# A change to a kernel

A Trainium2 kernel in Tile for eight cores. Each change is traced through the code before it is run; then its result is given, and at the end why.

## The inputs

From the reference program:

~~~python
kernel_name = 'mk_conv_attn_hybrid_d2_conv_nchw128_f0c822'
~~~

The reference program's inputs, by name, type and shape, before any split over the cores:

~~~text
x: bfloat16 [8, 128, 48, 48]
L0_conv_Wq: bfloat16 [128, 128]
L0_conv_bq: bfloat16 [128]
L0_conv_Wk: bfloat16 [128, 128]
L0_conv_bk: bfloat16 [128]
L0_conv_Wv: bfloat16 [128, 128]
L0_conv_bv: bfloat16 [128]
L0_conv_se_w1: bfloat16 [8, 128]
L0_conv_se_w2: bfloat16 [128, 8]
L0_conv_gamma: bfloat16 [1]
L1_ffn_router_w: bfloat16 [128, 8]
L1_ffn_router_b: bfloat16 [8]
L1_ffn_expert_w: bfloat16 [8, 128, 128]
L1_ffn_expert_b: bfloat16 [8, 128]
~~~

## The kernel

This version passes the check below.

~~~python
from contextlib import ExitStack
from concourse import mybir, bass, masks
F32 = mybir.dt.float32
BF = mybir.dt.bfloat16
U32 = mybir.dt.uint32
ALU = mybir.AluOpType
ACT = mybir.ActivationFunctionType
N = 2304
C = 128
NB = N // 128
E = 8
L1_CHUNKS = [3] * 6
L2_CHUNKS = [3, 3, 3, 2, 2, 2, 2, 1]
MAXB = 3
LOOKAHEAD = 2
def input_shard_spec():
    return {"x": (("core_a", "core_b", "hbm"), None, None, None)}
def spans(sizes):
    res, s = [], 0
    for n in sizes:
        res.append((s, n))
        s += n
    return res
def kernel(tc, ins, outs):
    nc = tc.nc
    out = outs[0]
    with ExitStack() as st:
        const = st.enter_context(tc.sbuf_pool(name="const", bufs=1))
        small = st.enter_context(tc.sbuf_pool(name="small", bufs=4))
        work = st.enter_context(tc.sbuf_pool(name="work", bufs=3))
        ywpool = st.enter_context(tc.sbuf_pool(name="yw", bufs=7))
        ppool = st.enter_context(tc.sbuf_pool(name="pp", bufs=8))
        ps_s = st.enter_context(tc.psum_pool(name="ps_s", bufs=3))
        ps_av = st.enter_context(tc.psum_pool(name="ps_av", bufs=2))
        ps_m = st.enter_context(tc.psum_pool(name="ps_m", bufs=3))
        def misc(shape, dt=F32):
            return ps_m.tile(shape, dt, name="misc", tag="misc")
        def load(name, shape, src, eng=None, dt=BF):
            tl = const.tile(shape, dt, name=name)
            (eng or nc.sync).dma_start(out=tl[:], in_=src)
            return tl
        x_sb = const.tile([C, N], BF, name="x_sb")
        xv = ins["x"].rearrange("b c h w -> (b c) (h w)")
        for k in range(6):
            nc.sync.dma_start(out=x_sb[:, k * 384:(k + 1) * 384], in_=xv[:, k * 384:(k + 1) * 384])
        warm = const.tile([C, 1], F32, name="warm")
        nc.vector.memset(warm[:], 0.0)
        nc.scalar.activation(warm[:], warm[:], ACT.Exp)
        blank = const.tile([C, 512], BF, name="blank")
        nc.vector.memset(blank[:], 0.0)
        def keep_warm(n, cols):
            wp = misc([C, 512])
            for _ in range(n):
                nc.tensor.matmul(wp[:, 0:cols], lhsT=blank[:, 0:128], rhs=blank[:, 0:cols], start=True, stop=True)
        wq = load("wq", [C, C], ins["L0_conv_Wq"][:, :])
        wk = load("wk", [C, C], ins["L0_conv_Wk"][:, :])
        bq = load("bq", [C, 1], ins["L0_conv_bq"][:].unsqueeze(1))
        wv = load("wv", [C, C], ins["L0_conv_Wv"][:, :])
        gam = load("gam", [C, 1], ins["L0_conv_gamma"][:].unsqueeze(0).to_broadcast([C, 1]))
        bv = load("bv", [C, 1], ins["L0_conv_bv"][:].unsqueeze(1))
        w1 = load("w1", [8, C], ins["L0_conv_se_w1"][:, :])
        w2 = load("w2", [C, 8], ins["L0_conv_se_w2"][:, :])
        rw = load("rw", [C, E], ins["L1_ffn_router_w"][:, :])
        rb = load("rb", [C, E], ins["L1_ffn_router_b"][:].unsqueeze(0).to_broadcast([C, E]))
        we = load("we", [C, E, C], ins["L1_ffn_expert_w"][:, :, :].rearrange("e d c -> d e c"))
        eb = const.tile([C, C], BF, name="eb")
        nc.gpsimd.memset(eb[:], 0.0)
        nc.sync.dma_start(out=eb[0:E, :], in_=ins["L1_ffn_expert_b"][:, :])
        gTs = const.tile([C, 3, 384], BF, name="gTs")
        gmat = const.tile([C, C], F32, name="gmat")
        nc.gpsimd.memset(gmat[:], 1.0 / 6.0)
        g3 = gmat[:].rearrange("p (q r) -> p q r", r=4)
        nc.gpsimd.affine_select(out=g3, in_=g3, pattern=[[-4, 32], [0, 4]], compare_op=ALU.is_ge, fill=0.0,
                                base=0, channel_multiplier=1)
        nc.gpsimd.affine_select(out=g3, in_=g3, pattern=[[4, 32], [0, 4]], compare_op=ALU.is_ge, fill=0.0,
                                base=3, channel_multiplier=-1)
        gmat2 = const.tile([C, C], F32, name="gmat2")
        nc.gpsimd.tensor_scalar(gmat2[:], gmat[:], 1.0 / 1536.0, None, op0=ALU.mult)
        epsc = const.tile([C, 3], F32, name="epsc")
        nc.gpsimd.memset(epsc[:], 0.0)
        nc.gpsimd.memset(epsc[:, 1:2], 1.5e-5)
        mhalf = const.tile([C, MAXB], F32, name="mhalf")
        nc.gpsimd.memset(mhalf[:], -0.5)
        ident = const.tile([C, C], BF, name="ident")
        masks.make_identity(nc, ident[:])
        identf = const.tile([C, C], F32, name="identf")
        nc.gpsimd.tensor_copy(identf[:], ident[:])
        iota8 = const.tile([C, E], U32, name="iota8")
        nc.gpsimd.iota(iota8[:], pattern=[[1, E]], base=0, channel_multiplier=0)
        v = const.tile([C, NB, 130], BF, name="v")
        nc.gpsimd.memset(v[:, :, 128:129], 1.0)
        s = const.tile([C, NB, 130], BF, name="s")
        nc.gpsimd.memset(s[:, :, 128:129], 1.0)
        stats = const.tile([C, 4, 6], F32, name="stats")
        for q, k in enumerate((0, 1, 4, 5)):
            nc.vector.bn_stats(stats[:, q, :], x_sb[:, k * 384:(k + 1) * 384])
        asum = const.tile([C, 2, 3], F32, name="asum")
        scrap = const.tile([C, 4, 384], BF, name="scrap")
        for q, k in enumerate((2, 3)):
            xs = x_sb[:, k * 384:(k + 1) * 384]
            nc.scalar.activation(scrap[:, 2 * q, :], xs, ACT.Identity, accum_out=asum[:, q, 0:1])
            nc.scalar.activation(scrap[:, 2 * q + 1, :], xs, ACT.Square, accum_out=asum[:, q, 1:2])
            nc.vector.tensor_scalar_mul(asum[:, q, 2:3], asum[:, q, 0:1], -1.0)
        mv = const.tile([C, 3], F32, name="mv")
        nc.vector.bn_aggr(mv[:, 0:2], stats[:].rearrange("p a b -> p (a b)"))
        nc.vector.scalar_tensor_tensor(mv[:, 1:2], mv[:, 0:1], mv[:, 0:1], mv[:, 1:2], op0=ALU.mult, op1=ALU.add)
        nc.vector.tensor_scalar_mul(mv[:, 2:3], mv[:, 0:1], -1.0)
        gps = misc([C, 3])
        def group_stats():
            nc.tensor.matmul(gps[:], lhsT=gmat[:], rhs=epsc[:], start=True, stop=False)
            for q in range(2):
                nc.tensor.matmul(gps[:], lhsT=gmat2[:], rhs=asum[:, q, :], start=False, stop=False)
            nc.tensor.matmul(gps[:], lhsT=gmat[:], rhs=mv[:], start=False, stop=True)
        aps = misc([C, C])
        at = const.tile([C, C], BF, name="at")
        ab = const.tile([C, 1], F32, name="ab")
        wvt = const.tile([C, C], BF, name="wvt")
        gst = const.tile([C, 3], F32, name="gst")
        ve = const.tile([C, 1], F32, name="ve")
        rstd = const.tile([C, 1], F32, name="rstd")
        xn = const.tile([C, N], BF, name="xn")
        def xn_chunk(k):
            sl = slice(k * 384, (k + 1) * 384)
            nc.vector.tensor_scalar(xn[:, sl], x_sb[:, sl], gst[:, 0:1], rstd[:, 0:1],
                                    op0=ALU.subtract, op1=ALU.mult)
        def fold_weights():
            nc.tensor.matmul(aps[:], lhsT=wq[:], rhs=wk[:], start=True, stop=True)
            nc.scalar.copy(at[:], aps[:])
            abps = misc([C, 1])
            nc.tensor.matmul(abps[:], lhsT=wk[:], rhs=bq[:], start=True, stop=True)
            nc.scalar.copy(ab[:], abps[:])
        def fold_values():
            wvps = misc([C, C], BF)
            nc.tensor.transpose(wvps[:], wv[:], ident[:])
            nc.vector.tensor_scalar_mul(wvt[:], wvps[:], gam[:, 0:1])
        g = const.tile([C, N], BF, name="g")
        def g_chunk(k):
            sl = slice(k * 384, (k + 1) * 384)
            gp = misc([C, 384])
            nc.tensor.matmul(gp[:], lhsT=at[:], rhs=xn[:, sl], start=True, stop=True)
            if k == 0:
                nc.scalar.activation(g[:, sl], gp[:], ACT.Identity, bias=ab[:, 0:1])
            else:
                nc.vector.tensor_scalar_add(g[:, sl], gp[:], ab[:, 0:1])
        def v_chunk(k):
            vp = misc([C, 3, C])
            for b in range(3):
                j = k * 3 + b
                nc.tensor.matmul(vp[:, b, :], lhsT=xn[:, j * 128:(j + 1) * 128], rhs=wvt[:], start=True, stop=True)
            nc.vector.tensor_copy(v[:, k * 3:(k + 1) * 3, 0:128], vp[:])
        xr = const.tile([C, N], F32, name="xr")
        xrt = const.tile([C, NB, C], F32, name="xrt")
        w1t = const.tile([C, 8], F32, name="w1t")
        w2t = const.tile([8, C], F32, name="w2t")
        ym = const.tile([C, 1], F32, name="ym")
        h1 = const.tile([8, 1], F32, name="h1")
        yr = const.tile([C, 1], F32, name="yr")
        alpha = const.tile([C, 1], F32, name="alpha")
        beta = const.tile([C, 1], F32, name="beta")
        def se_weights():
            w1ps = misc([C, 8], BF)
            nc.tensor.transpose(w1ps[:], w1[:], ident[0:8, 0:8])
            nc.vector.tensor_copy(w1t[:], w1ps[:])
            w2ps = misc([8, C], BF)
            nc.tensor.transpose(w2ps[:], w2[:], ident[:])
            nc.vector.tensor_copy(w2t[:], w2ps[:])
            nc.vector.tensor_add(ym[:], asum[:, 0, 0:1], asum[:, 1, 0:1])
            nc.vector.tensor_scalar(ym[:], ym[:], 1.0 / 2304.0, gst[:, 0:1], op0=ALU.mult, op1=ALU.subtract)
            nc.vector.scalar_tensor_tensor(ym[:], mv[:, 0:1], 2.0 / 3.0, ym[:], op0=ALU.mult, op1=ALU.add)
            nc.vector.tensor_mul(ym[:], ym[:], rstd[:])
        def se_hidden():
            h1p = misc([8, 1])
            nc.tensor.matmul(h1p[:], lhsT=w1t[:], rhs=ym[:], start=True, stop=True)
            nc.vector.tensor_scalar_max(h1[:], h1p[:], 0.0)
        def se_gate():
            h2p = misc([C, 1])
            nc.tensor.matmul(h2p[:], lhsT=w2t[:], rhs=h1[:], start=True, stop=True)
            ysig = const.tile([C, 1], F32, name="ysig")
            nc.scalar.activation(ysig[:], h2p[:], ACT.Tanh, scale=0.5)
            nc.vector.tensor_scalar(ysig[:], ysig[:], 0.5, 0.5, op0=ALU.mult, op1=ALU.add)
            nc.vector.tensor_mul(yr[:], ysig[:], rstd[:])
            nc.vector.tensor_scalar_add(alpha[:], yr[:], 1.0)
            gbv = const.tile([C, 1], F32, name="gbv")
            nc.vector.tensor_mul(gbv[:], gam[:], bv[:])
            nc.vector.scalar_tensor_tensor(beta[:], yr[:], gst[:, 2:3], gbv[:], op0=ALU.mult, op1=ALU.add)
            for k in range(6):
                sl = slice(k * 384, (k + 1) * 384)
                nc.gpsimd.tensor_scalar(xr[:, sl], x_sb[:, sl], alpha[:, 0:1], beta[:, 0:1],
                                        op0=ALU.mult, op1=ALU.add)
            nc.gpsimd.tensor_scalar(we[:], we[:], 0.5, None, op0=ALU.mult)
            nc.gpsimd.tensor_scalar(eb[0:E, :], eb[0:E, :], 0.5, None, op0=ALU.mult)
        def xr_chunk(k):
            xp = misc([C, 3, C])
            for b in range(3):
                j = k * 3 + b
                nc.tensor.transpose(xp[:, b, :], xr[:, j * 128:(j + 1) * 128], identf[:])
            nc.vector.tensor_copy(xrt[:, k * 3:(k + 1) * 3, :], xp[:])
        def norm_rows(src, b0, nb):
            mvb = small.tile([C, MAXB, 2], F32, name="mvb", tag="mvb")
            for b in range(nb):
                s6 = small.tile([C, 6], F32, name="s6", tag="s6")
                nc.vector.bn_stats(s6[:], src[:, b0 + b, :])
                nc.vector.bn_aggr(mvb[:, b, :], s6[:])
            ve_ = small.tile([C, MAXB], F32, name="ve_", tag="ve_")
            nc.vector.tensor_scalar_add(ve_[:, 0:nb], mvb[:, 0:nb, 1], 1e-5)
            rs = small.tile([C, MAXB], F32, name="rs", tag="rs")
            nc.gpsimd.tensor_tensor(rs[:, 0:nb], ve_[:, 0:nb], mhalf[:, 0:nb], op=ALU.pow)
            return mvb, rs
        t = const.tile([C, NB, C], F32, name="t")
        sT = const.tile([C, N], BF, name="sT")
        t2 = const.tile([C, NB, C], F32, name="t2")
        every = const.tile([C, 8, N], BF, name="every")
        rlall = const.tile([C, NB], F32, name="rlall")
        varall = const.tile([C, NB], F32, name="varall")
        nc.gpsimd.memset(gTs[:], 0.0)
        ones = const.tile([C, 1], BF, name="ones")
        nc.gpsimd.memset(ones[:], 1.0)
        seen = const.tile([1, 8], F32, name="seen")
        mine = const.tile([1, 1], F32, name="mine")
        def pick_experts(hT, gates, nb):
            lp = misc([C, MAXB, E])
            for b in range(nb):
                nc.tensor.matmul(lp[:, b, :], lhsT=hT[:, b * 128:(b + 1) * 128], rhs=rw[:], start=True, stop=True)
            lg = small.tile([C, MAXB, E], F32, name="lg", tag="lg")
            nc.vector.tensor_add(lg[:, 0:nb], lp[:, 0:nb], rb[:].unsqueeze(1).to_broadcast([C, nb, E]))
            top = small.tile([C, MAXB, 8], F32, name="top", tag="top")
            idx = small.tile([C, MAXB, 8], U32, name="idx", tag="idx")
            for b in range(nb):
                nc.vector.max(top[:, b, :], lg[:, b, :])
            dd = small.tile([C, MAXB], F32, name="dd", tag="dd")
            nc.vector.tensor_sub(dd[:, 0:nb], top[:, 0:nb, 0], top[:, 0:nb, 1])
            th = small.tile([C, 2 * MAXB], F32, name="th", tag="th")
            nc.scalar.activation(th[:, 0:nb], dd[:, 0:nb], ACT.Tanh, scale=0.5)
            nc.scalar.activation(th[:, nb:2 * nb], dd[:, 0:nb], ACT.Tanh, scale=-0.5)
            for b in range(nb):
                nc.vector.max_index(idx[:, b, :], top[:, b, :], lg[:, b, :])
            eq = small.tile([C, 2 * MAXB, E], F32, name="eq", tag="eq")
            eqv = eq[:, 0:2 * nb]
            nc.vector.tensor_tensor(eqv.rearrange("p (r b) e -> p r b e", r=2),
                                    iota8[:].unsqueeze(1).unsqueeze(1).to_broadcast([C, 2, nb, E]),
                                    idx[:, 0:nb, 0:2].rearrange("p b r -> p r b").unsqueeze(3).to_broadcast([C, 2, nb, E]),
                                    op=ALU.is_equal)
            nc.vector.scalar_tensor_tensor(eqv, th[:, 0:2 * nb].unsqueeze(2).to_broadcast([C, 2 * nb, E]), 1.0, eqv,
                                           op0=ALU.add, op1=ALU.mult)
            g32 = small.tile([C, MAXB, E], F32, name="g32", tag="g32")
            nc.vector.tensor_add(g32[:, 0:nb], eq[:, 0:nb], eq[:, nb:2 * nb])
            nc.vector.tensor_copy(gates[:, 0:nb], g32[:, 0:nb])
            return g32
        def gather_to_out(cc, recv, part, sl):
            inc = cc.remote_dma_broadcast_einops(every[:, :, sl], part, remote_sem=recv, repeat="R p f -> S p R f")
            cc.wait_inc(recv, inc, acquire=[every[:, :, sl]])
            nc.sync.dma_start(out=out.rearrange("r c h w -> c r (h w)")[:, :, sl], in_=every[:, :, sl])
        def guard_count():
            ok = const.tile([C, NB], F32, name="ok")
            okb = const.tile([C, NB], BF, name="okb")
            nc.vector.tensor_scalar(ok[:], rlall[:], 1e-25, None, op0=ALU.is_ge)
            nc.vector.scalar_tensor_tensor(ok[:], rlall[:], 1e25, ok[:], op0=ALU.is_le, op1=ALU.mult)
            nc.vector.scalar_tensor_tensor(okb[:], varall[:], 2e-5, ok[:], op0=ALU.is_ge, op1=ALU.mult)
            fl = misc([1, NB])
            nc.tensor.matmul(fl[:], lhsT=ones[:], rhs=okb[:], start=True, stop=True)
            nc.vector.reduce_sum(mine[:], fl[:], axis=mybir.AxisListType.X)
        def guard_share():
            recv = cc.sems[len(L2_CHUNKS)]
            inc = cc.remote_dma_broadcast_einops(seen[:].unsqueeze(2), mine[:], remote_sem=recv,
                                                 repeat="R p f -> S p R f")
            cc.wait_inc(recv, inc, acquire=[seen[:]])
        def guard_flag():
            tot = const.tile([1, 1], F32, name="tot")
            nc.vector.reduce_sum(tot[:], seen[:], axis=mybir.AxisListType.X)
            bad = const.tile([1, 1], mybir.dt.int32, name="bad")
            nc.vector.tensor_scalar(bad[:], tot[:], 8.0 * N - 0.5, None, op0=ALU.is_lt)
            state["bad"] = bad
        def recompute():
            def attend(ib, queries, keys, vals):
                row, prow = xr, x_sb
                for k in range(6):
                    sp = ps_s.tile([C, 512], F32, name="sp", tag="sp")
                    nc.tensor.matmul(sp[:, 0:384], lhsT=queries[:, bass.ds(ib * 128, 128)], rhs=keys[:, k * 384:(k + 1) * 384],
                                     start=True, stop=True)
                    nc.vector.tensor_copy(row[:, k * 384:(k + 1) * 384], sp[:, 0:384])
                neg = small.tile([C, 1], F32, name="neg", tag="neg")
                nc.vector.reduce_max(neg[:], row[:], axis=mybir.AxisListType.X)
                nc.vector.tensor_scalar_mul(neg[:], neg[:], -1.0)
                nc.scalar.activation(prow[:], row[:], ACT.Exp, bias=neg[:, 0:1])
                av = ps_av.tile([C, MAXB, 129], F32, name="av", tag="av")
                for k in range(6):
                    tp = misc([C, 384], BF)
                    for b in range(3):
                        j = k * 3 + b
                        nc.tensor.transpose(tp[:, b * 128:(b + 1) * 128], prow[:, j * 128:(j + 1) * 128], ident[:])
                    pt = ppool.tile([C, 512], BF, name="p", tag="p")
                    nc.vector.tensor_copy(pt[:, 0:384], tp[:])
                    for b in range(3):
                        j = k * 3 + b
                        nc.tensor.matmul(av[:, 0, :], lhsT=pt[:, b * 128:(b + 1) * 128], rhs=vals[:, j, 0:129],
                                         start=(j == 0), stop=(j == NB - 1))
                rl = small.tile([C, MAXB], F32, name="rl", tag="rl")
                nc.vector.reciprocal(rl[:, 0:1], av[:, 0, 128:129])
                return av, rl
            def normed_transpose(src, dst, dst_t):
                mvb, rs = norm_rows(src, 0, 1)
                nc.vector.tensor_scalar(dst, src[:, 0, :], mvb[:, 0, 0:1], rs[:, 0:1], op0=ALU.subtract, op1=ALU.mult)
                tp = misc([C, 384], BF)
                nc.tensor.transpose(tp[:, 0:128], dst, ident[:])
                nc.vector.tensor_copy(dst_t, tp[:, 0:128])
            tb = const.tile([C, 1, C], F32, name="tb")
            sb = const.tile([C, C], BF, name="sb")
            with tc.For_i(0, NB) as ib:
                av, rl = attend(ib, g, xn, v)
                nc.vector.scalar_tensor_tensor(tb[:, 0, :], av[:, 0, 0:128], rl[:, 0:1],
                                               xrt[:, bass.ds(ib, 1), :].rearrange("p a c -> p (a c)"),
                                               op0=ALU.mult, op1=ALU.add)
                nc.vector.tensor_copy(t[:, bass.ds(ib, 1), :], tb[:])
                normed_transpose(tb, sb[:], sT[:, bass.ds(ib * 128, 128)])
                nc.vector.tensor_copy(s[:, bass.ds(ib, 1), 0:128], sb[:].unsqueeze(1))
            with tc.For_i(0, NB) as ib:
                av, rl = attend(ib, sT, sT, s)
                nc.vector.scalar_tensor_tensor(tb[:, 0, :], av[:, 0, 0:128], rl[:, 0:1],
                                               t[:, bass.ds(ib, 1), :].rearrange("p a c -> p (a c)"),
                                               op0=ALU.mult, op1=ALU.add)
                hT = work.tile([C, 384], BF, name="hT", tag="hT")
                normed_transpose(tb, sb[:], hT[:, 0:128])
                gates = small.tile([C, MAXB, E], BF, name="gates", tag="gates")
                g32 = pick_experts(hT, gates, 1)
                gtp = misc([E, 384], BF)
                nc.tensor.transpose(gtp[:, 0:128], gates[:, 0, :], ident[:])
                gT = gTs[:, 0, :]
                nc.scalar.copy(gT[0:E, 0:128], gtp[:, 0:128])
                yw = ywpool.tile([C, E, C], BF, name="yw", tag="yw")
                zb = work.tile([C, MAXB, C], BF, name="z", tag="z")
                nc.vector.tensor_copy(zb[:, 0, :], tb[:, 0, :])
                for q in range(2):
                    gated(yw, hT, g32, 0, q, False)
                op = misc([C, MAXB, C])
                nc.tensor.matmul(op[:, 0, :], lhsT=eb[:], rhs=gT[:, 0:128], start=True, stop=False)
                nc.tensor.matmul(op[:, 0, :], lhsT=zb[:, 0, :], rhs=ident[:], start=False, stop=False)
                for e in range(E):
                    nc.tensor.matmul(op[:, 0, :], lhsT=yw[:, e, :], rhs=ident[:], start=False, stop=(e == E - 1))
                nc.scalar.copy(g[:, bass.ds(ib * 128, 128)], op[:, 0, :])
            with tc.collective(replica_groups=[list(range(8))], shared_outs=[every[:]], sems=1) as cc2:
                gather_to_out(cc2, cc2.sems[0], g[:], slice(0, N))
        clock = [0]
        items = []
        drained = []
        state = {}
        class item:
            def __init__(self, f, cost, base, after=(), held=False):
                self.f, self.cost, self.base, self.after, self.held, self.out = f, cost, base, after, held, None
                items.append(self)
            def ready(self):
                if any(dep.out is None for dep, _ in self.after):
                    return float("inf")
                return max([self.base] + [dep.out + d for dep, d in self.after])
            def emit(self):
                items.remove(self)
                self.out = max(clock[0], self.ready())
                self.f()
                clock[0] += self.cost
        def fill(room, quiet):
            while room > 0:
                able = [(it.ready(), n, it) for n, it in enumerate(items) if not (quiet and it.held)]
                if not able or min(able)[0] > clock[0]:
                    return
                it = min(able)[2]
                it.emit()
                room -= it.cost
        def post1(k, b0, nb, av):
            rl = rlall[:, b0:b0 + nb]
            nc.vector.reciprocal(rl, av[:, 0:nb, 128])
            for b in range(nb):
                nc.vector.scalar_tensor_tensor(t[:, b0 + b, :], av[:, b, 0:128], rl[:, b:b + 1], xrt[:, b0 + b, :],
                                               op0=ALU.mult, op1=ALU.add)
            mvb, rs = norm_rows(t, b0, nb)
            nc.gpsimd.tensor_copy(varall[:, b0:b0 + nb], mvb[:, 0:nb, 1])
            for b in range(nb):
                nc.vector.tensor_scalar(s[:, b0 + b, 0:128], t[:, b0 + b, :], mvb[:, b, 0:1], rs[:, b:b + 1],
                                        op0=ALU.subtract, op1=ALU.mult)
            def transposes():
                tp = misc([C, 384], BF)
                for b in range(nb):
                    nc.tensor.transpose(tp[:, b * 128:(b + 1) * 128], s[:, b0 + b, 0:128], ident[:])
                nc.vector.tensor_copy(sT[:, b0 * 128:(b0 + nb) * 128], tp[:, 0:nb * 128])
            item(transposes, 200, clock[0] + (4300 if b0 + nb == NB else 5400))
        def gated(yw, hT, g32, b, q, on_act):
            spare = drained and b % 2 == 0
            yp = ps_s.tile([C, 4, C], F32, name="sp", tag="sp") if spare else misc([C, 4, C])
            nc.tensor.matmul(yp[:].rearrange("p e c -> p (e c)"), lhsT=hT[:, b * 128:(b + 1) * 128],
                             rhs=we[:, q * 4:(q + 1) * 4, :].rearrange("p e c -> p (e c)"), start=True, stop=True)
            if on_act:
                for e in range(4):
                    nc.scalar.activation(yw[:, q * 4 + e, :], yp[:, e, :], ACT.Copy,
                                         scale=g32[:, b, q * 4 + e:q * 4 + e + 1])
            else:
                nc.vector.tensor_tensor(yw[:, q * 4:(q + 1) * 4, :], yp[:],
                                        g32[:, b, q * 4:(q + 1) * 4].unsqueeze(2).to_broadcast([C, 4, C]),
                                        op=ALU.mult)
        def post2(k, b0, nb, av):
            W = nb * 128
            tail = len(L2_CHUNKS) - 1 - k
            on_pe = (nb - 1,) if tail >= 3 else (0, 1, 2)
            rl = small.tile([C, MAXB], F32, name="rl", tag="rl")
            nc.vector.reciprocal(rl[:, 0:nb], av[:, 0:nb, 128])
            for b in range(nb):
                nc.vector.scalar_tensor_tensor(t2[:, b0 + b, :], av[:, b, 0:128], rl[:, b:b + 1], t[:, b0 + b, :],
                                               op0=ALU.mult, op1=ALU.add)
            mvb, rs = norm_rows(t2, b0, nb)
            hn = work.tile([C, MAXB, C], BF, name="hn", tag="hn")
            hT = work.tile([C, 384], BF, name="hT", tag="hT")
            gates = small.tile([C, MAXB, E], BF, name="gates", tag="gates")
            gT = gTs[:, k % 3, :]
            oT = work.tile([C, 384], BF, name="oT", tag="oT")
            z = work.tile([C, MAXB, C], BF, name="z", tag="z")
            yws = [ywpool.tile([C, E, C], BF, name="yw", tag="yw") for _ in range(nb)]
            st = {}
            for b in range(nb):
                nc.vector.tensor_scalar(hn[:, b, :], t2[:, b0 + b, :], mvb[:, b, 0:1], rs[:, b:b + 1],
                                        op0=ALU.subtract, op1=ALU.mult)
            def transposes():
                hp = misc([C, 384], BF)
                for b in range(nb):
                    nc.tensor.transpose(hp[:, b * 128:(b + 1) * 128], hn[:, b, :], ident[:])
                nc.scalar.copy(hT[:, 0:W], hp[:, 0:W])
                for b in range(nb):
                    if b in on_pe:
                        nc.gpsimd.tensor_copy(z[:, b, :], t2[:, b0 + b, :])
            def router():
                st["g32"] = pick_experts(hT, gates, nb)
            def gate_t():
                gtp = misc([E, 384], BF)
                for b in range(nb):
                    nc.tensor.transpose(gtp[:, b * 128:(b + 1) * 128], gates[:, b, :], ident[:])
                nc.scalar.copy(gT[0:E, 0:W], gtp[:, 0:W])
            def expert(b, q):
                return lambda: gated(yws[b], hT, st["g32"], b, q, tail <= 1 and q == 1)
            def total(b):
                def f():
                    yw = yws[b]
                    nc.gpsimd.tensor_add(yw[:, 0:4], yw[:, 0:4], yw[:, 4:8])
                    nc.gpsimd.tensor_add(yw[:, 0:2], yw[:, 0:2], yw[:, 2:4])
                    nc.gpsimd.tensor_add(yw[:, 0], yw[:, 0], yw[:, 1])
                    nc.gpsimd.tensor_add(z[:, b, :], yw[:, 0], t2[:, b0 + b, :])
                return f
            def finish():
                op = misc([C, MAXB, C])
                mms = [(op[:, 0:nb, :].rearrange("p b c -> p (b c)"), eb[:], gT[:, 0:W])]
                for b in range(nb):
                    mms.append((op[:, b, :], z[:, b, :], ident[:]))
                    if b in on_pe:
                        mms += [(op[:, b, :], yws[b][:, e, :], ident[:]) for e in range(E)]
                for n, (o, lhsT, rhs) in enumerate(mms):
                    nc.tensor.matmul(o, lhsT=lhsT, rhs=rhs, start=(n == 0), stop=(n == len(mms) - 1))
                nc.scalar.copy(oT[:, 0:W], op[:, 0:nb, :].rearrange("p b c -> p (b c)"))
                gather_to_out(cc, cc.sems[k], oT[:, 0:W], slice(b0 * 128, (b0 + nb) * 128))
            tr = item(transposes, 66 * nb, clock[0] + 2000 + 1000 * nb)
            ro = item(router, 20 * nb, 0, [(tr, 950)])
            gt = item(gate_t, 66 * nb, 0, [(ro, 4500 if tail else 2400)])
            prev, gap = ro, 2300 + 100 * nb
            after = [(gt, 700)]
            for b in range(nb):
                for q in range(2):
                    prev, gap = item(expert(b, q), 262, 0, [(prev, gap)], held=tail > 1), 700
                if b not in on_pe:
                    after.append((item(total(b), 0, 0, [(prev, 700)]), 2700))
            after.append((prev, 1300))
            item(finish, 66 * nb + 528 * len([b for b in range(nb) if b in on_pe]) + 66 * nb, 0, after)
        steps = []
        for layer, chunks in ((1, L1_CHUNKS), (2, L2_CHUNKS)):
            for k, (b0, nb) in enumerate(spans(chunks)):
                per = (3, 2, 1)[nb - 1]
                steps += [(layer, k, b0, nb, range(j, j + per)) for j in range(0, NB, per)]
        ptiles = {}
        avs = {}
        def scores(i):
            layer, k, b0, nb, js = steps[i]
            W = nb * 128
            keys, queries = (xn, g) if layer == 1 else (sT, sT)
            sp = ps_s.tile([C, 512], F32, name="sp", tag="sp")
            for n, j in enumerate(js):
                nc.tensor.matmul(sp[:, n * W:(n + 1) * W], lhsT=keys[:, j * 128:(j + 1) * 128],
                                 rhs=queries[:, b0 * 128:b0 * 128 + W], start=True, stop=True)
            W *= len(js)
            p = ppool.tile([C, 512], BF, name="p", tag="p")
            nc.scalar.activation(p[:, 0:W], sp[:, 0:W], ACT.Exp, bias=(0.0 if layer == 1 else -128.0))
            ptiles[i] = p
        def accumulate(i):
            layer, k, b0, nb, js = steps[i]
            if js[0] == 0:
                avs[layer, k] = ps_av.tile([C, MAXB, 129], F32, name="av", tag="av")
            av = avs[layer, k]
            p = ptiles.pop(i)
            vals = v if layer == 1 else s
            for n, j in enumerate(js):
                for b in range(nb):
                    q = n * nb + b
                    nc.tensor.matmul(av[:, b, :], lhsT=p[:, q * 128:(q + 1) * 128], rhs=vals[:, j, 0:129],
                                     start=(j == 0 and b == 0), stop=(j == NB - 1 and b == nb - 1))
        def step_cost(i):
            return 132 * steps[i][3] * len(steps[i][4])
        total = len(steps)
        with (tc.collective(replica_groups=[list(range(8))], shared_outs=[every[:], seen[:]],
                            sems=len(L2_CHUNKS) + 1) as cc,
              tc.manual_schedule(engines={mybir.EngineType.PE})):
            keep_warm(11, 512)
            group_stats()
            nc.vector.tensor_scalar(ve[:], gps[:, 0:1], gps[:, 2:3], gps[:, 1:2], op0=ALU.mult, op1=ALU.add)
            nc.vector.tensor_copy(gst[:], gps[:])
            nc.gpsimd.tensor_tensor(rstd[:], ve[:], mhalf[:, 0:1], op=ALU.pow)
            fold_weights()
            fold_values()
            keep_warm(6, 128)
            xn_chunk(0)
            g_chunk(0)
            v_chunk(0)
            xn_chunk(1)
            scores(0)
            scores(1)
            xn_chunk(2)
            for k in range(3, 6):
                item((lambda k: lambda: xn_chunk(k))(k), 0, 200 + 900 * (k - 3))
            for n, k in enumerate(range(1, 6)):
                item((lambda k: lambda: v_chunk(k))(k), 200, 250 + 1100 * n)
            se = item(se_weights, 140, 1000)
            se = item(se_hidden, 20, 0, [(se, 1500)])
            se = item(se_gate, 20, 0, [(se, 900)])
            for k in range(6):
                item((lambda k: lambda: xr_chunk(k))(k), 400, 6000 + 1000 * k)
            for k in range(1, 6):
                item((lambda k: lambda: g_chunk(k))(k), 200, 6200 + 7000 * (k - 1))
            ended = -9999
            for i in range(total):
                if i + LOOKAHEAD < total:
                    scores(i + LOOKAHEAD)
                layer, k, b0, nb, js = steps[i]
                fill(330, layer == 2 and clock[0] < ended)
                accumulate(i)
                clock[0] += step_cost(i)
                if js[-1] == NB - 1:
                    av = avs.pop((layer, k))
                    if layer == 1:
                        post1(k, b0, nb, av)
                        if k == len(L1_CHUNKS) - 1:
                            gc = item(guard_count, 20, clock[0] + 5600)
                            gs = item(guard_share, 0, 0, [(gc, 2400)])
                            item(guard_flag, 0, 0, [(gs, 8000)])
                    else:
                        post2(k, b0, nb, av)
                        ended = clock[0] + 900 + 650 * nb
            drained.append(True)
            wp = ps_s.tile([C, 512], F32, name="sp", tag="sp")
            while items:
                it = min((it.ready(), n, it) for n, it in enumerate(items))[2]
                while clock[0] + 66 < it.ready():
                    nc.tensor.matmul(wp[:, 0:128], lhsT=blank[:, 0:128], rhs=blank[:, 0:128], start=True, stop=True)
                    clock[0] += 66
                it.emit()
        with tc.If(nc.values_load(state["bad"][:], min_val=0, max_val=1) != 0, preferred_fallthrough_block=False):
            recompute()
~~~

## The check

Each version is built for the chip and then run in the instruction-level simulator with its race detector on. The run must end, and the outputs must be finite and agree with the reference within bounds. A version can fail by a data race, a semaphore race, a deadlock, NaN or inf, wrong values, a read of memory that it has not written, or a refusal by the build. The simulator fills memory that was never written with NaN and refuses most reads of bytes that still belong to an earlier tile. Tile gives a tile its slot at its first write; tiles of one tag take their slots in the order in which the code first writes them, while other ready work may be reordered; a deadlock over slots is found when the kernel is built.

## Change 1, to the kernel above

~~~diff
--- before.py
+++ after.py
@@ -27,8 +27,8 @@
     with ExitStack() as st:
         const = st.enter_context(tc.sbuf_pool(name="const", bufs=1))
         small = st.enter_context(tc.sbuf_pool(name="small", bufs=4))
-        work = st.enter_context(tc.sbuf_pool(name="work", bufs=3))
-        ywpool = st.enter_context(tc.sbuf_pool(name="yw", bufs=7))
+        work = st.enter_context(tc.sbuf_pool(name="work", bufs=5))
+        ywpool = st.enter_context(tc.sbuf_pool(name="yw", bufs=10))
         ppool = st.enter_context(tc.sbuf_pool(name="pp", bufs=8))
         ps_s = st.enter_context(tc.psum_pool(name="ps_s", bufs=3))
         ps_av = st.enter_context(tc.psum_pool(name="ps_av", bufs=2))
@@ -66,7 +66,7 @@
         eb = const.tile([C, C], BF, name="eb")
         nc.gpsimd.memset(eb[:], 0.0)
         nc.sync.dma_start(out=eb[0:E, :], in_=ins["L1_ffn_expert_b"][:, :])
-        gTs = const.tile([C, 3, 384], BF, name="gTs")
+        gTs = const.tile([C, 5, 384], BF, name="gTs")
         gmat = const.tile([C, C], F32, name="gmat")
         nc.gpsimd.memset(gmat[:], 1.0 / 6.0)
         g3 = gmat[:].rearrange("p (q r) -> p q r", r=4)
@@ -187,6 +187,7 @@
                 sl = slice(k * 384, (k + 1) * 384)
                 nc.gpsimd.tensor_scalar(xr[:, sl], x_sb[:, sl], alpha[:, 0:1], beta[:, 0:1],
                                         op0=ALU.mult, op1=ALU.add)
+        def halve_experts():
             nc.gpsimd.tensor_scalar(we[:], we[:], 0.5, None, op0=ALU.mult)
             nc.gpsimd.tensor_scalar(eb[0:E, :], eb[0:E, :], 0.5, None, op0=ALU.mult)
         def xr_chunk(k):
@@ -195,17 +196,19 @@
                 j = k * 3 + b
                 nc.tensor.transpose(xp[:, b, :], xr[:, j * 128:(j + 1) * 128], identf[:])
             nc.vector.tensor_copy(xrt[:, k * 3:(k + 1) * 3, :], xp[:])
-        def norm_rows(src, b0, nb):
+        def row_stats(src, b0, nb):
             mvb = small.tile([C, MAXB, 2], F32, name="mvb", tag="mvb")
+            s6 = small.tile([C, MAXB, 6], F32, name="s6", tag="s6")
             for b in range(nb):
-                s6 = small.tile([C, 6], F32, name="s6", tag="s6")
-                nc.vector.bn_stats(s6[:], src[:, b0 + b, :])
-                nc.vector.bn_aggr(mvb[:, b, :], s6[:])
+                nc.vector.bn_stats(s6[:, b, :], src[:, b0 + b, :])
+            for b in range(nb):
+                nc.vector.bn_aggr(mvb[:, b, :], s6[:, b, :])
             ve_ = small.tile([C, MAXB], F32, name="ve_", tag="ve_")
             nc.vector.tensor_scalar_add(ve_[:, 0:nb], mvb[:, 0:nb, 1], 1e-5)
             rs = small.tile([C, MAXB], F32, name="rs", tag="rs")
+            return mvb, ve_, rs
+        def row_rstd(ve_, rs, nb):
             nc.gpsimd.tensor_tensor(rs[:, 0:nb], ve_[:, 0:nb], mhalf[:, 0:nb], op=ALU.pow)
-            return mvb, rs
         t = const.tile([C, NB, C], F32, name="t")
         sT = const.tile([C, N], BF, name="sT")
         t2 = const.tile([C, NB, C], F32, name="t2")
@@ -217,7 +220,7 @@
         nc.gpsimd.memset(ones[:], 1.0)
         seen = const.tile([1, 8], F32, name="seen")
         mine = const.tile([1, 1], F32, name="mine")
-        def pick_experts(hT, gates, nb):
+        def pick_experts(hT, nb):
             lp = misc([C, MAXB, E])
             for b in range(nb):
                 nc.tensor.matmul(lp[:, b, :], lhsT=hT[:, b * 128:(b + 1) * 128], rhs=rw[:], start=True, stop=True)
@@ -235,11 +238,13 @@
             for b in range(nb):
                 nc.vector.max_index(idx[:, b, :], top[:, b, :], lg[:, b, :])
             eq = small.tile([C, 2 * MAXB, E], F32, name="eq", tag="eq")
-            eqv = eq[:, 0:2 * nb]
-            nc.vector.tensor_tensor(eqv.rearrange("p (r b) e -> p r b e", r=2),
+            nc.vector.tensor_tensor(eq[:, 0:2 * nb].rearrange("p (r b) e -> p r b e", r=2),
                                     iota8[:].unsqueeze(1).unsqueeze(1).to_broadcast([C, 2, nb, E]),
                                     idx[:, 0:nb, 0:2].rearrange("p b r -> p r b").unsqueeze(3).to_broadcast([C, 2, nb, E]),
                                     op=ALU.is_equal)
+            return th, eq
+        def gate_values(th, eq, gates, nb):
+            eqv = eq[:, 0:2 * nb]
             nc.vector.scalar_tensor_tensor(eqv, th[:, 0:2 * nb].unsqueeze(2).to_broadcast([C, 2 * nb, E]), 1.0, eqv,
                                            op0=ALU.add, op1=ALU.mult)
             g32 = small.tile([C, MAXB, E], F32, name="g32", tag="g32")
@@ -298,7 +303,8 @@
                 nc.vector.reciprocal(rl[:, 0:1], av[:, 0, 128:129])
                 return av, rl
             def normed_transpose(src, dst, dst_t):
-                mvb, rs = norm_rows(src, 0, 1)
+                mvb, ve_, rs = row_stats(src, 0, 1)
+                row_rstd(ve_, rs, 1)
                 nc.vector.tensor_scalar(dst, src[:, 0, :], mvb[:, 0, 0:1], rs[:, 0:1], op0=ALU.subtract, op1=ALU.mult)
                 tp = misc([C, 384], BF)
                 nc.tensor.transpose(tp[:, 0:128], dst, ident[:])
@@ -321,7 +327,7 @@
                 hT = work.tile([C, 384], BF, name="hT", tag="hT")
                 normed_transpose(tb, sb[:], hT[:, 0:128])
                 gates = small.tile([C, MAXB, E], BF, name="gates", tag="gates")
-                g32 = pick_experts(hT, gates, 1)
+                g32 = gate_values(*pick_experts(hT, 1), gates, 1)
                 gtp = misc([E, 384], BF)
                 nc.tensor.transpose(gtp[:, 0:128], gates[:, 0, :], ident[:])
                 gT = gTs[:, 0, :]
@@ -339,48 +345,65 @@
                 nc.scalar.copy(g[:, bass.ds(ib * 128, 128)], op[:, 0, :])
             with tc.collective(replica_groups=[list(range(8))], shared_outs=[every[:]], sems=1) as cc2:
                 gather_to_out(cc2, cc2.sems[0], g[:], slice(0, N))
-        clock = [0]
+        now = {"pe": 0, "dve": 0, "pool": 0, "act": 0}
         items = []
         drained = []
         state = {}
         class item:
-            def __init__(self, f, cost, base, after=(), held=False):
-                self.f, self.cost, self.base, self.after, self.held, self.out = f, cost, base, after, held, None
+            def __init__(self, f, after=(), base=0, pe=0, dve=0, pool=0, act=0):
+                self.f, self.after, self.base, self.out = f, after, base, None
+                self.cost = {"pe": pe, "dve": dve, "pool": pool, "act": act}
                 items.append(self)
             def ready(self):
                 if any(dep.out is None for dep, _ in self.after):
                     return float("inf")
-                return max([self.base] + [dep.out + d for dep, d in self.after])
+                at = max([self.base] + [dep.out + d for dep, d in self.after])
+                return max(at, now["dve"] - 500) if self.cost["pe"] and self.cost["dve"] else at
             def emit(self):
                 items.remove(self)
-                self.out = max(clock[0], self.ready())
+                at = self.ready()
+                for eng in ("pe", "dve", "pool", "act"):
+                    if self.cost[eng]:
+                        at = now[eng] = max(now[eng], at + (0 if eng == "pe" else 150)) + self.cost[eng]
+                self.out = at
                 self.f()
-                clock[0] += self.cost
-        def fill(room, quiet):
+        def fill(room):
             while room > 0:
-                able = [(it.ready(), n, it) for n, it in enumerate(items) if not (quiet and it.held)]
-                if not able or min(able)[0] > clock[0]:
+                able = [(it.ready(), n, it) for n, it in enumerate(items)]
+                if not able or min(able)[0] > now["pe"]:
                     return
                 it = min(able)[2]
                 it.emit()
-                room -= it.cost
+                room -= it.cost["pe"]
+        def normalise(k, b0, nb, av, rl, resid, res, dst, extra):
+            st = {}
+            def stats():
+                nc.vector.reciprocal(rl, av[:, 0:nb, 128])
+                for b in range(nb):
+                    nc.vector.scalar_tensor_tensor(res[:, b0 + b, :], av[:, b, 0:128], rl[:, b:b + 1],
+                                                   resid[:, b0 + b, :], op0=ALU.mult, op1=ALU.add)
+                st["mvb"], st["ve"], st["rs"] = row_stats(res, b0, nb)
+            def power():
+                row_rstd(st["ve"], st["rs"], nb)
+                extra(st["mvb"])
+            def scale():
+                for b in range(nb):
+                    nc.vector.tensor_scalar(dst[:, b, 0:128], res[:, b0 + b, :], st["mvb"][:, b, 0:1],
+                                            st["rs"][:, b:b + 1], op0=ALU.subtract, op1=ALU.mult)
+            it = item(stats, base=now["pe"], dve=700 + 540 * nb)
+            it.emit()
+            it = item(power, [(it, -400)], pool=(505, 664, 824)[nb - 1])
+            return item(scale, [(it, -150)], dve=256 * nb)
         def post1(k, b0, nb, av):
-            rl = rlall[:, b0:b0 + nb]
-            nc.vector.reciprocal(rl, av[:, 0:nb, 128])
-            for b in range(nb):
-                nc.vector.scalar_tensor_tensor(t[:, b0 + b, :], av[:, b, 0:128], rl[:, b:b + 1], xrt[:, b0 + b, :],
-                                               op0=ALU.mult, op1=ALU.add)
-            mvb, rs = norm_rows(t, b0, nb)
-            nc.gpsimd.tensor_copy(varall[:, b0:b0 + nb], mvb[:, 0:nb, 1])
-            for b in range(nb):
-                nc.vector.tensor_scalar(s[:, b0 + b, 0:128], t[:, b0 + b, :], mvb[:, b, 0:1], rs[:, b:b + 1],
-                                        op0=ALU.subtract, op1=ALU.mult)
+            def extra(mvb):
+                nc.gpsimd.tensor_copy(varall[:, b0:b0 + nb], mvb[:, 0:nb, 1])
             def transposes():
                 tp = misc([C, 384], BF)
                 for b in range(nb):
                     nc.tensor.transpose(tp[:, b * 128:(b + 1) * 128], s[:, b0 + b, 0:128], ident[:])
                 nc.vector.tensor_copy(sT[:, b0 * 128:(b0 + nb) * 128], tp[:, 0:nb * 128])
-            item(transposes, 200, clock[0] + (4300 if b0 + nb == NB else 5400))
+            it = normalise(k, b0, nb, av, rlall[:, b0:b0 + nb], xrt, t, s[:, b0:b0 + nb, :], extra)
+            item(transposes, [(it, 150 if b0 + nb < NB else -200)], pe=200, dve=265)
         def gated(yw, hT, g32, b, q, on_act):
             spare = drained and b % 2 == 0
             yp = ps_s.tile([C, 4, C], F32, name="sp", tag="sp") if spare else misc([C, 4, C])
@@ -399,43 +422,38 @@
             tail = len(L2_CHUNKS) - 1 - k
             on_pe = (nb - 1,) if tail >= 3 else (0, 1, 2)
             rl = small.tile([C, MAXB], F32, name="rl", tag="rl")
-            nc.vector.reciprocal(rl[:, 0:nb], av[:, 0:nb, 128])
-            for b in range(nb):
-                nc.vector.scalar_tensor_tensor(t2[:, b0 + b, :], av[:, b, 0:128], rl[:, b:b + 1], t[:, b0 + b, :],
-                                               op0=ALU.mult, op1=ALU.add)
-            mvb, rs = norm_rows(t2, b0, nb)
             hn = work.tile([C, MAXB, C], BF, name="hn", tag="hn")
             hT = work.tile([C, 384], BF, name="hT", tag="hT")
             gates = small.tile([C, MAXB, E], BF, name="gates", tag="gates")
-            gT = gTs[:, k % 3, :]
+            gT = gTs[:, k % 5, :]
             oT = work.tile([C, 384], BF, name="oT", tag="oT")
             z = work.tile([C, MAXB, C], BF, name="z", tag="z")
             yws = [ywpool.tile([C, E, C], BF, name="yw", tag="yw") for _ in range(nb)]
             st = {}
-            for b in range(nb):
-                nc.vector.tensor_scalar(hn[:, b, :], t2[:, b0 + b, :], mvb[:, b, 0:1], rs[:, b:b + 1],
-                                        op0=ALU.subtract, op1=ALU.mult)
+            def copy_z(mvb):
+                for b in range(nb):
+                    if b in on_pe:
+                        nc.gpsimd.tensor_copy(z[:, b, :], t2[:, b0 + b, :])
             def transposes():
                 hp = misc([C, 384], BF)
                 for b in range(nb):
                     nc.tensor.transpose(hp[:, b * 128:(b + 1) * 128], hn[:, b, :], ident[:])
                 nc.scalar.copy(hT[:, 0:W], hp[:, 0:W])
-                for b in range(nb):
-                    if b in on_pe:
-                        nc.gpsimd.tensor_copy(z[:, b, :], t2[:, b0 + b, :])
             def router():
-                st["g32"] = pick_experts(hT, gates, nb)
+                st["th"], st["eq"] = pick_experts(hT, nb)
+            def gate():
+                st["g32"] = gate_values(st["th"], st["eq"], gates, nb)
             def gate_t():
                 gtp = misc([E, 384], BF)
                 for b in range(nb):
                     nc.tensor.transpose(gtp[:, b * 128:(b + 1) * 128], gates[:, b, :], ident[:])
                 nc.scalar.copy(gT[0:E, 0:W], gtp[:, 0:W])
-            def expert(b, q):
-                return lambda: gated(yws[b], hT, st["g32"], b, q, tail <= 1 and q == 1)
-            def total(b):
+            def add_halves(b):
+                yw = yws[b]
+                return lambda: nc.gpsimd.tensor_add(yw[:, 0:4], yw[:, 0:4], yw[:, 4:8])
+            def add_rest(b):
                 def f():
                     yw = yws[b]
-                    nc.gpsimd.tensor_add(yw[:, 0:4], yw[:, 0:4], yw[:, 4:8])
                     nc.gpsimd.tensor_add(yw[:, 0:2], yw[:, 0:2], yw[:, 2:4])
                     nc.gpsimd.tensor_add(yw[:, 0], yw[:, 0], yw[:, 1])
                     nc.gpsimd.tensor_add(z[:, b, :], yw[:, 0], t2[:, b0 + b, :])
@@ -450,19 +468,25 @@
                 for n, (o, lhsT, rhs) in enumerate(mms):
                     nc.tensor.matmul(o, lhsT=lhsT, rhs=rhs, start=(n == 0), stop=(n == len(mms) - 1))
                 nc.scalar.copy(oT[:, 0:W], op[:, 0:nb, :].rearrange("p b c -> p (b c)"))
+            def send():
                 gather_to_out(cc, cc.sems[k], oT[:, 0:W], slice(b0 * 128, (b0 + nb) * 128))
-            tr = item(transposes, 66 * nb, clock[0] + 2000 + 1000 * nb)
-            ro = item(router, 20 * nb, 0, [(tr, 950)])
-            gt = item(gate_t, 66 * nb, 0, [(ro, 4500 if tail else 2400)])
-            prev, gap = ro, 2300 + 100 * nb
+            it = normalise(k, b0, nb, av, rl[:, 0:nb], t, t2, hn, copy_z)
+            it = item(transposes, [(it, 150)], pe=66 * nb)
+            it = item(router, [(it, 800)], pe=20 * nb, dve=500 + 154 * nb)
+            it = item(gate, [(it, 150)], dve=600)
+            gt = item(gate_t, [(it, 150)], pe=66 * nb)
             after = [(gt, 700)]
             for b in range(nb):
                 for q in range(2):
-                    prev, gap = item(expert(b, q), 262, 0, [(prev, gap)], held=tail > 1), 700
+                    on_act = tail <= 1 and q == 1
+                    y = item((lambda b, q, a: lambda: gated(yws[b], hT, st["g32"], b, q, a))(b, q, on_act),
+                             [(it, -300)], pe=262, dve=(0 if on_act else 610), act=(1010 if on_act else 0))
+                    after.append((y, 150))
                 if b not in on_pe:
-                    after.append((item(total(b), 0, 0, [(prev, 700)]), 2700))
-            after.append((prev, 1300))
-            item(finish, 66 * nb + 528 * len([b for b in range(nb) if b in on_pe]) + 66 * nb, 0, after)
+                    y = item(add_halves(b), [(y, 0)], pool=1150)
+                    after.append((item(add_rest(b), [(y, -100)], pool=1600), 100))
+            it = item(finish, after, pe=66 * nb * 2 + 528 * len([b for b in range(nb) if b in on_pe]))
+            item(send, [(it, 600)], pool=50)
         steps = []
         for layer, chunks in ((1, L1_CHUNKS), (2, L2_CHUNKS)):
             for k, (b0, nb) in enumerate(spans(chunks)):
@@ -499,7 +523,7 @@
         total = len(steps)
         with (tc.collective(replica_groups=[list(range(8))], shared_outs=[every[:], seen[:]],
                             sems=len(L2_CHUNKS) + 1) as cc,
-              tc.manual_schedule(engines={mybir.EngineType.PE})):
+              tc.manual_schedule(engines={mybir.EngineType.PE, mybir.EngineType.DVE, mybir.EngineType.Pool})):
             keep_warm(11, 512)
             group_stats()
             nc.vector.tensor_scalar(ve[:], gps[:, 0:1], gps[:, 2:3], gps[:, 1:2], op0=ALU.mult, op1=ALU.add)
@@ -516,42 +540,42 @@
             scores(1)
             xn_chunk(2)
             for k in range(3, 6):
-                item((lambda k: lambda: xn_chunk(k))(k), 0, 200 + 900 * (k - 3))
+                item((lambda k: lambda: xn_chunk(k))(k), base=200 + 900 * (k - 3), dve=290)
             for n, k in enumerate(range(1, 6)):
-                item((lambda k: lambda: v_chunk(k))(k), 200, 250 + 1100 * n)
-            se = item(se_weights, 140, 1000)
-            se = item(se_hidden, 20, 0, [(se, 1500)])
-            se = item(se_gate, 20, 0, [(se, 900)])
+                item((lambda k: lambda: v_chunk(k))(k), base=250 + 1100 * n, pe=200, dve=465)
+            se = item(se_weights, base=1000, pe=140, dve=600)
+            se = item(se_hidden, [(se, 150)], pe=20, dve=70)
+            se = item(se_gate, [(se, 150)], pe=20, dve=900, pool=3850)
+            item(halve_experts, base=18000, pool=1800)
             for k in range(6):
-                item((lambda k: lambda: xr_chunk(k))(k), 400, 6000 + 1000 * k)
+                item((lambda k: lambda: xr_chunk(k))(k), base=6000 + 1000 * k, pe=400, dve=465)
             for k in range(1, 6):
-                item((lambda k: lambda: g_chunk(k))(k), 200, 6200 + 7000 * (k - 1))
-            ended = -9999
+                item((lambda k: lambda: g_chunk(k))(k), base=6200 + 7000 * (k - 1), pe=200, dve=525)
             for i in range(total):
                 if i + LOOKAHEAD < total:
                     scores(i + LOOKAHEAD)
                 layer, k, b0, nb, js = steps[i]
-                fill(330, layer == 2 and clock[0] < ended)
+                fill(330)
                 accumulate(i)
-                clock[0] += step_cost(i)
+                now["pe"] += step_cost(i)
+                now["act"] = max(now["act"], now["pe"] - 800)
                 if js[-1] == NB - 1:
                     av = avs.pop((layer, k))
                     if layer == 1:
                         post1(k, b0, nb, av)
                         if k == len(L1_CHUNKS) - 1:
-                            gc = item(guard_count, 20, clock[0] + 5600)
-                            gs = item(guard_share, 0, 0, [(gc, 2400)])
-                            item(guard_flag, 0, 0, [(gs, 8000)])
+                            gc = item(guard_count, base=now["pe"] + 5600, pe=20, dve=400)
+                            gs = item(guard_share, [(gc, 300)], pool=50)
+                            item(guard_flag, [(gs, 8000)], dve=200)
                     else:
                         post2(k, b0, nb, av)
-                        ended = clock[0] + 900 + 650 * nb
             drained.append(True)
             wp = ps_s.tile([C, 512], F32, name="sp", tag="sp")
             while items:
                 it = min((it.ready(), n, it) for n, it in enumerate(items))[2]
-                while clock[0] + 66 < it.ready():
+                while it.cost["pe"] and now["pe"] + 66 < it.ready():
                     nc.tensor.matmul(wp[:, 0:128], lhsT=blank[:, 0:128], rhs=blank[:, 0:128], start=True, stop=True)
-                    clock[0] += 66
+                    now["pe"] += 66
                 it.emit()
         with tc.If(nc.values_load(state["bad"][:], min_val=0, max_val=1) != 0, preferred_fallthrough_block=False):
             recompute()
~~~

### Trace

1. The hunks in order.
- `work` bufs 3→5 and `ywpool` 7→10. `gTs` goes from 3 to 5 planes.
- The halving of `we` and `eb` moves from `se_gate` to `halve_experts`.
- `norm_rows` becomes `row_stats` plus `row_rstd`, and `s6` becomes one `[C, MAXB, 6]` tile.
- `pick_experts` is split, with `gate_values` holding the second half.
- `recompute` calls the new names.
- `clock` becomes `now` with four engines. `item` and `fill` are rewritten and `held` goes.
- `normalise` is new. `post1` and `post2` become item chains, and `gT` uses `k % 5`.
- `total` is split into `add_halves` and `add_rest`; `send` leaves `finish`.
- `manual_schedule` now covers PE, DVE and Pool.
- Costs of the start items change, as does the drain loop.

2. Space. `work` has four tags of 768 B, so two more slots add 6144 B. `yw` adds 3 × 2048 = 6144 B, `gTs` 1536 B, `s6` a little. The large constants (`every` 36864, four fp32 arrays of 9216, four bf16 arrays of 4608, `v` and `s` 4680 each, and the rest) come to about 116 KB. `work` is 15 KB, `yw` 20 KB, `pp` 8 KB, `small` a few KB: under 175 KB. The Trainium skill's SBUF page gives about 208 KiB usable. PSUM stays at 3 + 2 + 3 = 8 banks. Space closes.

3. Operands. `dst[:, b, 0:128]` indexes `hn` (a tile) or `s[:, b0:b0+nb, :]`, three dimensions either way. `gate_values(*pick_experts(hT, 1), gates, 1)` binds th, eq, gates, nb. Pool operations touch only SBUF: `yw`, `z`, `t2`, `varall`, `mvb` and others. No GpSimd operand is in PSUM.

4. The main question: since emission order is now program order for three engines, can a reader be emitted before its writer? A read emitted early would find memory not yet written. The start must be run by hand; one layer 1 step costs 132·3 = 396.
- i=0: nothing is due; pe 396.
- i=1: `xn_chunk(3)` goes (dve 640), then `v_chunk(1)` (pe 596, dve 1211). `accumulate(3)` needs it, two steps later.
- i=2: `se_weights` has base 1000 against pe 992, so it waits; pe 1388.
- i=3: `se_weights` (pe 1528, dve 2278), `xn_chunk(4)` (dve 2568). `v_chunk(2)` is held by `now["dve"] - 500` = 2068.
- i=5: `xn_chunk(5)` (dve 2858) moves that limit to 2358 against pe 2320, so `v_chunk(2)` is held again.
- i=6: pe 2716, `v_chunk(2)` goes inside `fill(330)`, which precedes `accumulate(6)`, its first reader. It is met with no step to spare.
- i=7: `v_chunk(3)`; i=8: `v_chunk(4)`; i=10: `v_chunk(5)`. They are needed at 9, 12 and 15.

`xn` chunks 3 to 5 exist by i=5, before `scores(9)` at i=7.

5. The run continues for `xr` and `g`. `se_hidden` goes at i=9 and `se_gate` at i=11 (pe 5536, dve 6635), so `xr` is written in program order before `xr_chunk(0)` at i=13. `g_chunk(1)` goes at i=14 (ready 6843, pe 7124). Its first reader is `scores(18)`, emitted at i=16. `xr_chunk(1..3)` follow at i=15, 16, 17. At the end of i=17 pe is 10108, and `post1(0)` emits `stats`, which reads `xrt` blocks 0 to 2 from `xr_chunk(0)`. Every writer precedes its reader.

6. Later chunks. A layer 1 chunk takes 7128 ns plus roughly 600 of items. `g_chunk(2)` has base 13200 and is needed at i=34, near 17600; the margin grows for k=3 to 5. `xr_chunk(4)` waits for dve 12647−500, far ahead of chunk 4. `halve_experts` has base 18000, inside layer 1, so `we` and `eb` are halved once, before the first `gated`.

7. The layer boundary. Does layer 2 read `sT` or `s` blocks 15 to 17 before they exist? Let T be the pe time at the end of layer 1, with dve not backlogged. `stats` ends at T+2470, `power` at T+3044, `scale` at T+3812, and `transposes` is ready at T+3612. `scores` for j=15 is emitted at layer 2 step 13, at T+5148 or later. `accumulate` reads `s` block 15 two steps after that. `power` (ready T+2070) also writes the last `varall` before `guard_count` at T+5600, because `fill` picks the least ready time. This closes with over 1 µs of model time.

8. Slots held across items. With `held` gone and items split, can a tag be needed while its holders' last accesses are still unemitted? For a 3-block chunk of layer 2, pe work is 7128 + 2952 = 10080. DVE work is 2320 + 768 + 962 + 600 + 3660 = 8310, and Pool about 6400. None exceeds the period. From T, for the first chunk of layer 2: `gate` ends near T+10450, experts near T+15650, `finish` near T+20100. So likely `yw` holds two chunks, 6 of 10; `z`, `hT` and `oT` two or three of 5; `g32` two of 4; `th` and `eq` live only from `router` to `gate`. For 2-block chunks pe is about 6900 against DVE 6140. The final three chunks need 2+2+1 `yw` tiles. `gTs` plane 0 returns with chunk 5, long after chunk 0's `finish`.

9. PSUM slots. Each `misc` tile is written and consumed within one item (`lp` inside `pick_experts`, `yp` inside `gated`, `op` inside `finish`). `av` is read in `stats`, which `it.emit()` issues at once, so two `av` slots suffice. In the drain `wp` holds one `ps_s` slot while `gated` rotates through the others.

10. Item dependencies in the tail. For `tail <= 1` and q=1, dve cost is 0, so `ready` lacks the dve limit and q=1 can go before q=0. Does anything read a half-written `yw`? `add_halves` exists only for `b not in on_pe`, and `on_pe` there is `(0, 1, 2)`. `finish` depends on every `y` through `after.append((y, 150))`. For `tail >= 3` both halves carry dve cost and tie, and list position puts q=0 first. Closed.

11. Values. `copy_z` runs in `power`, after `stats` writes `t2`, and `add_rest` fills the other `z` blocks before `finish`. The arithmetic is otherwise the same, with bn_stats batched per chunk.

12. Collectives. `send` issues the broadcast and then `wait_inc`, each chunk with its own `cc.sems[k]`. If the wait sits on Pool, an in-order Pool stalls there, but all eight cores emit the same order and each sends before it waits. The lowering of `wait_inc` is left out; the printed order shows no cycle.

13. Weighing. Nearest to failure is `v_chunk(2)`, emitted at i=6 in the very step whose `accumulate(6)` reads it; `fill(330)` standing before `accumulate(i)` closes it. The slot counts leave room, and program order on the three engines is itself a valid order. A residual risk lies in the collective's waits on a manually ordered Pool. The forecast is a pass.

Verdict before the run: it passes the check (chance of passing: 82 in 100).

### Result

The version passed the check.

## Why change 1 passed

A near version deadlocked:

~~~text
concourse.bass_interp.DeadlockException: Deadlock detected!
Tile z_2318 (needed by I-2374, InstTensorCopy from kernel.py::436) is waiting for a slot of tag 'z' (without tag= or offset=, a tile's tag is its name) of pool 'work' (bufs=3); all of that tag's slots are held by z_1845, z_1991, z_2147.
If the tiles on a line above must be live at the same time, raise bufs= for their tag or give some of them another tag.
Core 0, ins I-2375, InstTensorCopy from kernel.py::436 deadlocked waiting for instruction I-2374, InstTensorCopy from kernel.py::436 to start in instruction I-2375
[cut]
~~~

From that version to this one:

~~~diff
--- before.py
+++ after.py
@@ -28,6 +28,6 @@
         const = st.enter_context(tc.sbuf_pool(name="const", bufs=1))
         small = st.enter_context(tc.sbuf_pool(name="small", bufs=4))
-        work = st.enter_context(tc.sbuf_pool(name="work", bufs=3))
-        ywpool = st.enter_context(tc.sbuf_pool(name="yw", bufs=7))
+        work = st.enter_context(tc.sbuf_pool(name="work", bufs=5))
+        ywpool = st.enter_context(tc.sbuf_pool(name="yw", bufs=10))
         ppool = st.enter_context(tc.sbuf_pool(name="pp", bufs=8))
         ps_s = st.enter_context(tc.psum_pool(name="ps_s", bufs=3))
@@ -67,5 +67,5 @@
         nc.gpsimd.memset(eb[:], 0.0)
         nc.sync.dma_start(out=eb[0:E, :], in_=ins["L1_ffn_expert_b"][:, :])
-        gTs = const.tile([C, 3, 384], BF, name="gTs")
+        gTs = const.tile([C, 5, 384], BF, name="gTs")
         gmat = const.tile([C, C], F32, name="gmat")
         nc.gpsimd.memset(gmat[:], 1.0 / 6.0)
@@ -426,5 +426,5 @@
             hT = work.tile([C, 384], BF, name="hT", tag="hT")
             gates = small.tile([C, MAXB, E], BF, name="gates", tag="gates")
-            gT = gTs[:, k % 3, :]
+            gT = gTs[:, k % 5, :]
             oT = work.tile([C, 384], BF, name="oT", tag="oT")
             z = work.tile([C, MAXB, C], BF, name="z", tag="z")
~~~

The schedule is most easily broken by the number of chunks in flight in layer 2. `normalise` queues `power`, whose `copy_z` first-writes a chunk's `z`, early in that chunk's chain. `finish`, the last reader of `z`, comes much later. Pool and DVE now keep emission order, as PE already did.

The near version differs only in `bufs` and the `gTs` planes, none of which the item clock reads, so its emission order is this one's. Its message shows a fourth `z` (z_2318) wanted while z_1845, z_1991 and z_2147 hold all three slots. I-2374 and I-2375 are two copies from one line, so the chunk is likely k=5 or 6, where `on_pe` is `(0, 1, 2)` and nb is 2.

The rule, from the message and Tile: a first write waits for a released slot when all of its tag's slots are held. On an in-order Pool queue, any work behind the copy that an older `finish` needs, likely an older `add_rest`, then never runs.

`bufs=5` gives that fourth `z` a slot. Four successive chunks up to k=5 or 6 would hold 9 or 8 `yw` tiles if all four had theirs at once, above 7 and within 10; the message names only `z`, and a chunk's `yw` is first written later than its `z`. With `k % 5`, a `gate_t` three chunks ahead no longer shares a plane with a pending `finish`; `k % 3` would share it (not run separately). The original kernel scheduled only PE manually and copied `z` inside `transposes`.

On a chip. No chip run of this version is shown, and a pass in the simulator leaves that open.

The trace in hindsight. The forecast was right. Step 8 asked the deciding question and its conclusion holds, but its count is wrong. "`z`, `hT` and `oT` two or three of 5" is false at least for `z`: the near run, with the same emission order, needs a fourth while three are held. On the trace's count, `bufs=3` would have passed. "final three chunks need 2+2+1 `yw` tiles" is a right sum, but it stops at three chunks where the near run has four in flight; how many of those hold `yw` at once is not shown.

Step 9, "Each `misc` tile is written and consumed within one item", is false for `gps` and `aps`, which no item handles.

Step 13, "the collective's waits on a manually ordered Pool": by default `cc.wait_inc` executes nothing and holds no engine. Step 12 rested on that unprinted lowering.

Step 4's hand run recounts correctly. The pass settles the slot doubt for the build.

To carry over. When a change puts more engines in manual order and lets a tile's first write be emitted ahead of older chunks' last reads, count the chunks alive together from the emission order, short late chunks included, and compare that with `bufs` and with any hand-rotated planes.
